# A change to a kernel

A Trainium2 kernel in raw Bass. Each change is traced through the code before it is run; then its result is given, and at the end why.

## The inputs

The reference program's inputs, by name, type and shape:

~~~text
x: float32 [2, 256, 512]
ctx_4096: float32 [2, 512, 512]
L0_attn_norm_w: float32 [512]
L0_attn_in_proj_w: float32 [18560, 512]
L0_attn_conv_w: float32 [10240, 4]
L0_attn_conv_b: float32 [10240]
L0_attn_dt_bias: float32 [128]
L0_attn_A_log: float32 [128]
L0_attn_Dp: float32 [128]
L0_attn_gnorm_w: float32 [8192]
L0_attn_out_proj_w: float32 [512, 8192]
L0_xattn_Wq: float32 [512, 512]
L0_xattn_Wk: float32 [512, 128]
L0_xattn_Wv: float32 [512, 128]
L0_xattn_Wo: float32 [512, 512]
L0_ffn_gate_w: float32 [513, 3]
L0_ffn_gate_b: float32 [3]
L0_ffn_w1: float32 [3, 512, 512]
L0_ffn_b1: float32 [3, 512]
L0_ffn_w2: float32 [3, 512, 512]
L0_ffn_b2: float32 [3, 512]
~~~

## The kernel

This version passes the check below. Parts that the changes do not touch are left out, as marked.

~~~python
from contextlib import ExitStack
import concourse.bass as bass
from concourse import mybir
ALU = mybir.AluOpType
ACT = mybir.ActivationFunctionType
AX = mybir.AxisListType
F32 = mybir.dt.float32
BF16 = mybir.dt.bfloat16
F32R = mybir.dt.float32r
P = 128
NB, SEQ, D = 2, 256, 512
T = NB * SEQ
TT = T // P
KD = D // P
HEADS, HD, GROUPS, NST = 128, 64, 8, 128
DIN = HEADS * HD
TILES = DIN // P
U = TILES // GROUPS
HG = HEADS // GROUPS
# ... lines 20 to 22 left out
EB = SEQ
CS = 512
# ... lines 25 to 29 left out
NE = 3
VIS = int(SEQ * 0.3)
SEL_B = 35
RING = 3
# ... lines 34 to 41 stand in the diff
    def tile(self, k):
        u = self.s - k
        if u >= 0:
            return (self.g, u) if self.new and u < U else None
        u += SLOTS
        return (self.before, u) if self.before is not None and u < U else None
WR = 3
def decoder_program(nc, A):
    with ExitStack() as ctx:
        x_acc = ctx.enter_context(nc.sbuf_tensor("x_acc", [P, TT, D], F32))
        early = EarlyInputs(nc, ctx)
# ... lines 53 to 58 left out
        at = 0
# ... lines 60 to 65 left out
def ssm_block(nc, A, x_acc, early):
    acs_rows = nc.dram_tensor("acs_rows", [HEADS, T], F32).ap()
    exp_acs = nc.dram_tensor("exp_acs", [HEADS, NB, P], F32).ap()
    with ExitStack() as ctx:
        def sb(name, shape, dt=F32):
            return ctx.enter_context(nc.sbuf_tensor(name, shape, dt))
        def sem(name):
            return ctx.enter_context(nc.semaphore(name))
        def bank(name):
            return ctx.enter_context(nc.psum_tensor(name, [P, 512], F32))
        proj_ps = [bank("proj_ps0"), bank("proj_ps1")]
        tr_ps = bank("tr_ps")
        y_ps = bank("y_ps")
        out_ps = [bank("out_ps%d" % t) for t in range(TT)]
        ident = sb("ident", [P, P])
        causal = sb("causal", [P, P])
        ones = sb("ones", [P, P])
        norm_w = sb("norm_w", [P, KD])
        conv_w = sb("conv_w", [P, TILES + 2 * GROUPS, KC])
        conv_b = sb("conv_b", [P, TILES + 2 * GROUPS])
        d_skip = sb("d_skip", [P, TILES])
        gnorm = sb("gnorm", [P, TILES])
        dt_bias = sb("dt_bias", [P, 1])
# ... lines 89 to 91 left out
        dt_tok = sb("dt_tok", [P, TT, HEADS])
        acs_tok = sb("acs_tok", [P, TT, HEADS])
        dtd_tok = sb("dtd_tok", [P, NB, HEADS])
# ... lines 95 to 105 left out
        m_mat = sb("m_mat", [P, HG, T])
        conv_acc = sb("conv_acc", [P, 2, T])
        hid = sb("hid", [P, 2, T])
        gate = sb("gate", [P, 2, T])
# ... lines 110 to 117 left out
        rstd_g = sb("rstd_g", [P, TT])
        minus_half = sb("minus_half", [P, 8])
        ss = sb("ss", [P, TT])
        rs = sb("rs", [P, TT])
        lead = sb("lead", [P, 8])
        lead_act = sb("lead_act", [P, 2])
        bn6 = sb("bn6", [P, TT, 6])
        mv = sb("mv", [P, TT, 2])
        a_neg = sb("a_neg", [P, 1])
        a_exp = sb("a_exp", [P, 1])
        x_norm = m_mat[:, 0:4, :]
        dt_u = m_mat[:, 4, :]
        dt_abs = m_mat[:, 5, :]
        dt_e = m_mat[:, 6, :]
        dt_den = m_mat[:, 7, :]
        dt_z = m_mat[:, 8, :]
        dt_z2 = m_mat[:, 9, :]
        dt_s = m_mat[:, 10, :]
        dtT = m_mat[:, 11, :]
        acs = m_mat[:, 12, :]
        decT = m_mat[:, 14, 0:NB * P]
        eT = m_mat[:, 14, NB * P:2 * NB * P]
        aT = m_mat[:, 15, :]
        sq_junk = y_tmp[:, 0, :]
# ... lines 142 to 148 stand in the diff
        e_loaded = [sem(f"e_loaded{i}") for i in range(2)]; off_mat_done = sem("off_mat_done"); wo_loaded = [sem(f"wo_loaded{i}") for i in range(2)]
        scratch_out = sem("scratch_out");
        act_step = sem("act_step"); vec_step = sem("vec_step"); pool_step = sem("pool_step")
        pe_step = sem("pe_step")
        proj_ready = sem("proj_ready"); exp_done = sem("exp_done")
        tap_done = sem("tap_done"); conv_step = sem("conv_step"); conv_done = sem("conv_done")
        hid_ready = sem("hid_ready"); gate_done = sem("gate_done")
        tr_ready = sem("tr_ready"); hc_done = sem("hc_done"); hcd_done = sem("hcd_done")
        cb_ready = sem("cb_ready"); cb_done = sem("cb_done"); m_done = sem("m_done")
        y_ready = sem("y_ready"); within_done = sem("within_done")
        y_hi_done = sem("y_hi_done"); y_lo_done = sem("y_lo_done"); gated = sem("gated"); sq_done = sem("sq_done")
        squared = sem("squared"); wo_hi_done = sem("wo_hi_done"); wo_lo_done = sem("wo_lo_done"); ss_ready = sem("ss_ready"); ms_done = sem("ms_done")
# ... lines 161 to 173 stand in the diff
            sp.dma_start(w_dt, A["w_dt"]).then_inc(s_wdt, 16)
            def load_w(g, j):
                sp.dma_start(w_raw[:, j % WR], A["w_main"][bass.ds(g * PAIRS + j, 1)].rearrange(
                    "a p j k o -> (a p) j k o")).then_inc(w_loaded[j % WR], 16)
            def load_rows(g, u):
                sp.dma_start(m_mat[:, 2 * u:2 * u + 2, :],
                             acs_rows[bass.ds(g * HG + 2 * u, 2)].unsqueeze(0).to_broadcast([P, 2, T])
                             ).then_inc(row_loaded[u], 16)
            def load_e(g, u):
                src = exp_acs[bass.ds(g * HG + 2 * u, 2)]
                sp.dma_start(off_mat[:, u % 2], src.unsqueeze(0).to_broadcast([P, 2, NB, P])
                             ).then_inc(e_loaded[u % 2], 16)
# ... lines 186 to 188 left out
            for j in range(WR):
                load_w(0, j)
            for dst, src in ((conv_w, "conv_w"), (conv_b, "conv_b"), (d_skip, "d_skip"),
                             (gnorm, "gnorm")):
                sp.dma_start(dst[:], A[src]).then_inc(s_chan, 16)
# ... lines 194 to 210 stand in the diff
                load_w(g, j)
            def refill_wo(g, q):
                sp.wait_ge(wo_lo_done, U * g + 2 * (q - 2) + 2)
                load_wo(g, q)
# ... lines 215 to 220 left out
            def slot(at, last=False):
                s, g = at.s, at.g
                if at.tile(3):
                    refill_tile(*at.tile(3), last)
                if s + 4 < PAIRS:
                    refill_w(g, s + 4)
                elif not last:
                    refill_w(g + 1, s + 4 - PAIRS)
                if s in (4, 6):
                    refill_wo(g, s // 2)
                elif s == 8 and not last:
# ... lines 232 to 238 stand in the diff
                for s in range(3, SLOTS):
                    slot(Slot(s, g))
                for s in range(3):
                    slot(Slot(s, g + 1, g))
            for name, dst in (("wk", early.wk), ("ctxT", early.ctxT), ("wv", early.wv), ("wq", early.wq)):
                sp.dma_start(dst, A[name]).then_inc(early.loaded, 16)
            for s in range(3, SLOTS):
                slot(Slot(s, GROUPS - 1), True)
            sp.wait_ge(vec_step, V["ln"])
        @block.gpsimd
        def _(pool):
            nc.gpsimd.memset(minus_half[:], -0.5).then_inc(pool_step, 1)
            pool.wait_ge(pool_step, 1)
            pool.wait_ge(vec_step, V["ms"])
# ... lines 253 to 279 left out
            def slot(at):
                if at.tile(3):
                    gated_y(*at.tile(3))
                if at.tile(2):
                    off_matrix(*at.tile(2))
                if at.tile(3):
                    low_y(*at.tile(3))
                    add_sq(*at.tile(3))
                if at.s == 2 and at.before is not None:
                    pool.wait_ge(ms_done, at.before + 1 + 1)
                    nc.gpsimd.tensor_tensor(rstd_g[:], mean_sq[:], minus_half[:, 0:TT], ALU.pow
                                            ).then_inc(rstd_ready, 1)
# ... lines 292 to 298 left out
            for s in range(CUT, SLOTS):
                slot(Slot(s, GROUPS - 1))
            for s in range(CUT):
                slot(Slot(s, GROUPS, GROUPS - 1, False))
            pool.wait_ge(vec_step, V["var"])
# ... lines 304 to 331 stand in the diff
            def split_hi(g, n):
                j = n // 2
                act.wait_ge(w_loaded[j % WR], 16 * (PAIRS // WR * g + j // WR + 1))
# ... lines 335 to 344 stand in the diff
            def tap_c(g):
# ... lines 346 to 361 stand in the diff
                if u >= 2:
                    act.wait_ge(out_step, (U - 1) * g + u - 1)
                nc.scalar.activation(wo_hi[:, u % 2, :], wo_raw[:, u // 2 % 2, u % 2, :], ACT.Copy,
                                     scale=gnorm[:, bass.ds(g * U + u, 1)]).then_inc(wo_hi_done, 1)
            def high_y(g, u):
# ... lines 367 to 369 left out
                nc.scalar.copy(y_hi[:, u % 2, :], y_tmp[:, u % 2, :]).then_inc(y_hi_done, 1)
            def square(g, u):
                act.wait_ge(gated, U * g + u + 1)
                act.wait_ge(sq_done, U * g + u + 1)
                nc.scalar.activation(sq[:], y_tmp[:, u % 2, :], ACT.Square).then_inc(squared, 1)
            def magnitudes(g, u):
# ... lines 376 to 393 stand in the diff
                    tap_b(g)
                elif one:
                    tap_hid(*one)
                if at.new and not (last and 2 * s + 3 >= HV):
                    split_hi(g, 2 * s + 3)
                if at.new and s == 1:
                    silu_bc(g, 1)
                if three:
# ... lines 402 to 419 stand in the diff
                if three:
                    square(*three)
# ... lines 422 to 444 stand in the diff
                for s in range(CUT):
                    slot(Slot(s, g + 1, g))
            for s in range(CUT, SLOTS):
# ... lines 448 to 451 left out
        def _(dve):
            n = [0]
            def step(ins, name=None, wait=True):
                n[0] += 1
                ins.then_inc(vec_step, 1)
                if name:
                    assert V[name] == n[0], (name, n[0])
# ... lines 459 to 506 stand in the diff
                                        ).then_inc(h_low, 1)
            def split_lo(g, n):
                dve.wait_ge(w_hi_done, HV * g + n + 1)
                nc.vector.tensor_tensor(w_lo[:, n % WR].rearrange("p k o -> p (k o)"),
# ... lines 511 to 519 stand in the diff
                        acc[:, :, k:], src[:, :, :SEQ - k], conv_w[:, col, KC - 1 - k], acc[:, :, k:],
# ... lines 521 to 535 stand in the diff
                    hc[:, u % 2].rearrange("p c (h d) -> p c h d", h=2),
                    tr_ps[:].rearrange("p (c h d) -> p c h d", c=TT, h=2),
                    dt_tok[:, :, bass.ds(g * HG + 2 * u, 2)].unsqueeze(3).to_broadcast([P, TT, 2, HD]),
                    ALU.mult).then_inc(hc_done, 1)
                nc.vector.tensor_tensor(
                    hcd[:, u % 2].rearrange("p b (h d) -> p b h d", h=2),
                    tr_ps[:].rearrange("p (c h d) -> p c h d", c=TT, h=2)[:, 0:TT:2],
                    dtd_tok[:, :, bass.ds(g * HG + 2 * u, 2)].unsqueeze(3).to_broadcast([P, NB, 2, HD]),
                    ALU.mult).then_inc(hcd_done, 1)
            def mix_head(g, h):
                dve.wait_ge(exp_done, U * g + h // 2 + 1)
                nc.vector.tensor_tensor(m_mat[:, h, :], m_mat[:, h, :], cb[:], ALU.mult).then_inc(m_done, 1)
            def within(g, u):
                dve.wait_ge(y_ready, U * g + u + 1)
                if u >= 2:
                    dve.wait_ge(y_lo_done, U * g + u - 1 + 1)
                    dve.wait_ge(squared, U * g + u - 1)
                nc.vector.scalar_tensor_tensor(y_tmp[:, u % 2, :], hid[:, u % 2, :],
                                               d_skip[:, bass.ds(g * U + u, 1)], y_ps[:], ALU.mult, ALU.add
                                               ).then_inc(within_done, 1)
            def low_wo(g, u):
                dve.wait_ge(wo_hi_done, U * g + u + 1)
                nc.vector.scalar_tensor_tensor(wo_lo[:, u % 2, :], wo_raw[:, u // 2 % 2, u % 2, :],
                                               gnorm[:, bass.ds(g * U + u, 1)], wo_hi[:, u % 2, :].bitcast(F32),
# ... lines 560 to 569 stand in the diff
                                        y_ps[:].rearrange("p (c t) -> p c t", c=TT),
                                        causal[:].unsqueeze(1).to_broadcast([P, TT, P]), ALU.mult
                                        ).then_inc(cb_done, 1)
            def off_terms(g):
                dve.wait_ge(cb_ready, 2 * g + 2)
                nc.vector.tensor_copy(cb_off[:], tr_ps[:, NB * P:2 * NB * P].rearrange("p (b t) -> p b t", b=NB)
                                      ).then_inc(cb_done, 1)
            def mean(g, new):
# ... lines 578 to 581 left out
                nc.vector.tensor_scalar(mean_sq[:], tr_ps[:, 0:TT], 1.0 / GCH, EPS, ALU.mult, ALU.add
                                        ).then_inc(ms_done, 1)
# ... lines 584 to 590 left out
            def slot(at, last=False):
# ... lines 592 to 621 left out
                if at.new and s in ODD_AT:
                    if s < CUT:
                        odd_dif(g, ODD_AT[s])
                    elif not last:
# ... lines 626 to 638 stand in the diff
                for s in range(CUT):
                    slot(Slot(s, g + 1, g))
            for s in range(CUT, SLOTS):
# ... lines 642 to 644 left out
            dve.wait_ge(out_added, TT * (GROUPS + 1))
            for t in range(TT):
                step(nc.vector.bn_stats(bn6[:, t, :], x_acc[:, t, :]), wait=t == TT - 1)
            for t in range(TT):
                step(nc.vector.bn_aggr(mv[:, t, :], bn6[:, t, :]), wait=t == TT - 1)
            step(nc.vector.tensor_scalar(ss[:], mv[:, :, 1], EPS, None, ALU.add), "var")
            dve.wait_ge(pool_step, 3)
            for t in range(TT):
                step(nc.vector.tensor_scalar(x_acc[:, t, :], x_acc[:, t, :], mv[:, t, 0:1], rs[:, t:t + 1],
                                             ALU.subtract, ALU.mult), "ln" if t == TT - 1 else None, wait=False)
        @block.tensor
        def _(pe):
# ... lines 657 to 709 stand in the diff
                    pe.wait_ge(within_done, U * before + U)
                for c in range(TT):
# ... lines 712 to 719 stand in the diff
                                           start=True, stop=True)
                ins.then_inc(cb_ready, 1)
            def transposes(g, u, before):
                if u:
# ... lines 724 to 730 stand in the diff
                pe.wait_ge(hid_ready, (U + 2) * g + 3 + u + 1)
                for c in range(TT):
                    cols = slice(c * P, (c + 1) * P)
                    ins = nc.tensor.transpose(tr_ps[:, cols], hid[:, u % 2, cols], ident[:])
                ins.then_inc(tr_ready, 1)
            def within(g, u):
                if u == 0:
                    pe.wait_ge(cb_done, 2 * g + 1)
# ... lines 739 to 741 left out
                pe.wait_ge(m_done, HG * g + 2 * u + 2)
                pe.wait_ge(off_mat_done, U * g + u + 1)
                pe.wait_ge(hcd_done, U * g + u + 1)
                for c in range(TT):
                    cols = slice(c * P, (c + 1) * P)
# ... lines 747 to 777 left out
            def slot(at):
                s, g = at.s, at.g
                if at.new:
                    project(g, 2 * s)
                if s == 2 and at.before is not None:
                    sums(at.before, at.new)
                if at.new and s == 2:
                    off_products(g)
                if at.new:
                    project(g, 2 * s + 1)
                if s == 3 and at.before is not None:
                    out_proj(at.before, U - 1)
                elif s != 2 and at.tile(4):
# ... lines 791 to 802 stand in the diff
                for s in range(CUT):
                    slot(Slot(s, g + 1, g))
            for s in range(CUT, SLOTS):
# ... lines 806 to 808 left out
def attention_ffn_block(nc, A, x_acc, early):
# ... lines 810 to 813 left out
    with ExitStack() as ctx:
        def sb(name, shape, dt=F32):
            return ctx.enter_context(nc.sbuf_tensor(name, shape, dt))
        def sem(name):
            return ctx.enter_context(nc.semaphore(name))
# ... lines 819 to 824 left out
        ident = sb("ident2", [P, P])
# ... lines 826 to 837 left out
        first = sb("first", [P, P])
# ... lines 839 to 859 left out
        var = sb("varb", [P, TT])
        rs = sb("rsb", [P, TT])
        minus_half = sb("minus_halfb", [P, 8])
        lead = sb("leadb", [P, 8])
# ... lines 864 to 874 left out
        coef = sb("coef", [P, TT, NE])
# ... lines 876 to 980 left out
        def _(act):
# ... lines 982 to 998 left out
            def exps(kv, n):
                act.wait_ge(sc_ready, 8 * kv + n + 1)
                nc.scalar.activation(probs[:, n % 2, :], sc_ps[n % 2][:].rearrange("p a k -> p (a k)"), ACT.Exp
                                     ).then_inc(probs_done, 1)
# ... lines 1003 to 1033 left out
        def _(dve):
# ... lines 1035 to 1043 left out
            for b in range(NB):
                cols = slice(b * CS, (b + 1) * CS)
# ... lines 1046 to 1191 left out
        def _(pe):
# ... lines 1193 to 1363 left out
            ins.then_inc(sel_ready, 1)
            pe.wait_ge(w2_in, 16)
            pe.wait_ge(chain, SEL_B)
            down(0)
# ... lines 1368 to 1375 stand in the diff
    import numpy as np
    import concourse.bacc as bacc
    from concourse.bass_utils import run_bass_kernel_spmd
# ... lines 1379 to 1393 left out
    parts["w_dt"] = weight_tiles(wi[2 * DIN + 2 * GROUPS * NST:])[0]
# ... lines 1395 to 1435 left out
~~~

## The check

Each version is built for the chip and then run in the instruction-level simulator with its race detector on. The run must end, and the outputs must be finite and agree with the reference within bounds. A version can fail by a data race, a semaphore race, a deadlock, NaN or inf, wrong values, a read of memory that it has not written, or a refusal by the build. The simulator fills memory that was never written with NaN and refuses most reads of bytes that still belong to an earlier tile.

## Change 1, to the kernel above

~~~diff
--- before.py
+++ after.py
@@ -34,8 +34,9 @@
 PAIRS = U + 1
 SLOTS = PAIRS
 CUT = 4
+LOG1P = (2.000000007681759, 0.6666632164138134, 0.400245952306249, 0.2796515774527401, 0.28157778365472114)
 ODD_AT = {4: 0, 5: 1, 6: 2, 7: 3, 8: 4, 0: 5, 1: 6, 2: 7}
-ABS_AT = {5: 0, 6: 1, 7: 2, 8: 3, 0: 4, 1: 5, 2: 6, 3: 7}
+ABS_AT = {5: (0,), 6: (1,), 7: (2,), 8: (3,), 1: (4, 5), 2: (6,), 3: (7,)}
 class Slot:
     def __init__(self, s, g, before=None, new=True):
         self.s, self.g, self.before, self.new = s, g, before, new
@@ -142,7 +143,7 @@
         w_dt = gate[:, 0, :].rearrange("p (k o) -> p k o", k=KD)
         hT = [conv_acc[:, 0, :], conv_acc[:, 1, :], hid[:, 0, :], hid[:, 1, :]]
         x_tok = wo_raw[:].rearrange("p a b d -> p (a b) d")
-        h_split = sem("h_split"); h_low = sem("h_low"); s_const = sem("s_const"); s_chan = sem("s_chan"); s_x = sem("s_x"); s_wdt = sem("s_wdt")
+        h_split = sem("h_split"); h_low = sem("h_low"); s_const = sem("s_const"); s_chan = sem("s_chan"); s_x = [sem(f"s_x{t}") for t in range(TT)]; s_wdt = sem("s_wdt")
         w_loaded = [sem(f"w_loaded{i}") for i in range(WR)]
         w_hi_done = sem("w_hi_done"); w_lo_done = sem("w_lo_done")
         row_loaded = [sem(f"row_loaded{u}") for u in range(U)]; dif_odd = sem("dif_odd"); abs_done = sem("abs_done")
@@ -161,13 +162,15 @@
         rstd_ready = sem("rstd_ready"); out_step = sem("out_step"); out_ready = sem("out_ready"); out_added = sem("out_added")
         block = ctx.enter_context(nc.Block())
         HV = 2 * PAIRS
+        first_ps = (proj_ps[0], proj_ps[1], out_ps[1], out_ps[2])
         def hid_half(u):
             return 2 + 2 * u
         def gate_half(u):
             return 3 + 2 * u
         @block.sync
         def _(sp):
-            sp.dma_start(x_tok[:], A["x"]).then_inc(s_x, 16)
+            for t in range(TT):
+                sp.dma_start(x_tok[:, t], A["x"][:, t]).then_inc(s_x[t], 16)
             for dst, src in ((ident, "ident"), (causal, "causal"), (norm_w, "norm_w"), (dt_bias, "dt_bias"),
                              (a_log, "a_log")):
                 sp.dma_start(dst[:], A[src]).then_inc(s_const, 16)
@@ -194,17 +197,23 @@
             sp.wait_ge(vec_step, V["x2"])
             load_wo(0, 0)
             load_wo(0, 1)
+            sp.wait_ge(w_lo_done, 2)
+            load_w(0, WR)
             sp.wait_ge(vec_step, V["acs"])
             sp.dma_start(acs_rows, acs).then_inc(scratch_out, 16)
+            sp.wait_ge(scratch_out, 16)
+            load_rows(0, 0)
             sp.wait_ge(act_step, S["eT"])
             sp.dma_start(exp_acs.rearrange("h b t -> h (b t)"), eT).then_inc(scratch_out, 16)
+            load_rows(0, 1)
             sp.wait_ge(scratch_out, 32)
+            load_e(0, 0)
+            load_rows(0, 2)
+            load_e(0, 1)
+            for u in range(3, 5):
+                load_rows(0, u)
             sp.wait_ge(vec_step, V["start"])
-            for u in range(4):
-                load_rows(0, u)
-            load_e(0, 0)
-            load_e(0, 1)
-            for u in range(4, U):
+            for u in range(5, U):
                 load_rows(0, u)
             def refill_w(g, j):
                 sp.wait_ge(w_lo_done, HV * g + 2 * (j - WR) + 2)
@@ -232,7 +241,6 @@
                     refill_wo(g + 1, 0)
                 elif s == 1 and at.before is not None:
                     refill_wo(g, 1)
-            refill_w(0, 3)
             for s in range(3):
                 slot(Slot(s, 0))
             with sp.Fori(0, GROUPS - 1) as g:
@@ -304,28 +312,16 @@
             nc.gpsimd.tensor_tensor(rs[:], ss[:], minus_half[:, 0:TT], ALU.pow).then_inc(pool_step, 1)
         @block.scalar
         def _(act):
-            act.wait_ge(s_x, 16)
+            act.wait_ge(vec_step, 1)
+            for k, s in enumerate((hid_ready, gate_done)):
+                nc.scalar.copy(lead_act[:, k:k + 1], ones[:, 0:1]).then_inc(s, 1)
             for t in range(TT):
+                act.wait_ge(s_x[t], 16)
                 nc.scalar.activation(sq_junk, x_tok[:, t, :], ACT.Square, accum_out=ss[:, t:t + 1]).then_inc(act_step, 1)
                 if t < TT - 1:
                     act.wait_ge(act_step, t + 1)
             act.wait_ge(s_const, 5 * 16)
             nc.scalar.activation(a_exp[:], a_log[:], ACT.Exp).then_inc(act_step, 1)
-            act.wait_ge(pe_step, E["dt"])
-            act.wait_ge(vec_step, V["u"])
-            nc.scalar.activation(dt_abs, dt_u, ACT.Abs).then_inc(act_step, 1)
-            act.wait_ge(act_step, 6)
-            nc.scalar.activation(dt_e, dt_abs, ACT.Exp, scale=-1.0).then_inc(act_step, 1)
-            act.wait_ge(vec_step, V["acs"])
-            for b in range(NB):
-                last = acs[:, b * EB + P - 1:b * EB + P]
-                nc.scalar.activation(decT[:, b * P:(b + 1) * P], acs[:, b * EB:b * EB + P], ACT.Exp, bias=last,
-                                     scale=-1.0).then_inc(act_step, 1)
-            nc.scalar.activation(eT.rearrange("p (b t) -> p b t", b=NB),
-                                 acs.rearrange("p (b t) -> p b t", b=NB)[:, :, P:2 * P], ACT.Exp).then_inc(act_step, 1)
-            act.wait_ge(s_chan, 4 * 16)
-            for k, s in enumerate((hid_ready, gate_done)):
-                nc.scalar.copy(lead_act[:, k:k + 1], ones[:, 0:1]).then_inc(s, 1)
             for k in range(KD):
                 act.wait_ge(vec_step, V["hT%d" % k])
                 nc.scalar.copy(h_hi[:, k, :], hT[k]).then_inc(h_split, 1)
@@ -335,10 +331,12 @@
                 act.wait_ge(proj_ready, HV * g + n + 1)
                 nc.scalar.copy(w_hi[:, n % WR].rearrange("p k o -> p (k o)"),
                                w_raw[:, j % WR, n % 2].rearrange("p k o -> p (k o)")).then_inc(w_hi_done, 1)
-            def tap(g, n, col, ps):
+            def tap(g, n, col, ps, acc=None):
                 act.wait_ge(proj_ready, HV * g + (hid_half(n - 2) if n >= 2 else n) + 1 + WR)
-                act.wait_ge(hid_ready, (U + 2) * g + max(n - 1, 0) + 1)
-                nc.scalar.activation(conv_acc[:, n % 2, :], ps[:], ACT.Identity, bias=conv_b[:, col],
+                if acc is None:
+                    act.wait_ge(hid_ready, (U + 2) * g + max(n - 1, 0) + 1)
+                    acc = conv_acc[:, n % 2, :]
+                nc.scalar.activation(acc, ps[:], ACT.Identity, bias=conv_b[:, col],
                                      scale=conv_w[:, col, KC - 1]).then_inc(tap_done, 1)
             def tap_b(g):
                 tap(g, 0, bass.ds(TILES + g, 1), proj_ps[0])
@@ -346,16 +344,18 @@
                 tap(g, 1, bass.ds(TILES + GROUPS + g, 1), proj_ps[1])
             def tap_hid(g, u):
                 tap(g, 2 + u, bass.ds(g * U + u, 1), proj_ps[0])
-            def silu(g, n, dst):
+            def silu(g, n, dst, acc=None):
                 act.wait_ge(conv_done, (U + 2) * g + n + 1 + 1)
-                nc.scalar.activation(dst, conv_acc[:, n % 2, :], ACT.Silu).then_inc(hid_ready, 1)
+                nc.scalar.activation(dst, conv_acc[:, n % 2, :] if acc is None else acc, ACT.Silu
+                                     ).then_inc(hid_ready, 1)
             def silu_bc(g, n):
                 silu(g, n, bT[:] if n == 0 else cT[:])
             def silu_hid(g, u):
                 silu(g, 2 + u, hid[:, u % 2, :])
-            def silu_gate(g, u):
+            def silu_gate(g, u, ps=None):
                 act.wait_ge(proj_ready, HV * g + gate_half(u) + 1 + WR)
-                nc.scalar.activation(gate[:, u % 2, :], proj_ps[1][:], ACT.Silu).then_inc(gate_done, 1)
+                nc.scalar.activation(gate[:, u % 2, :], (proj_ps[1] if ps is None else ps)[:], ACT.Silu
+                                     ).then_inc(gate_done, 1)
             def scale_wo(g, u):
                 if u % 2 == 0:
                     act.wait_ge(wo_loaded[u // 2 % 2], 16 * (2 * g + u // 4 + 1))
@@ -376,18 +376,54 @@
                 act.wait_ge(row_loaded[u], 16 * g + 16)
                 for c in range(TT):
                     cols = slice(c * P, (c + 1) * P)
-                    nc.scalar.activation(m_mat[:, 2 * u, cols], m_mat[:, 2 * u, cols], ACT.Abs, scale=-1.0,
-                                         bias=acs_tok[:, c, bass.ds(g * HG + 2 * u, 1)])
-                act.wait_ge(dif_odd, U * g + u + 1)
-                nc.scalar.activation(m_mat[:, 2 * u + 1, :], m_mat[:, 2 * u + 1, :], ACT.Abs).then_inc(abs_done, 1)
+                    ins = nc.scalar.activation(m_mat[:, 2 * u, cols], m_mat[:, 2 * u, cols], ACT.Abs, scale=-1.0,
+                                               bias=acs_tok[:, c, bass.ds(g * HG + 2 * u, 1)])
+                ins.then_inc(abs_done, 1)
             def exps(g, u):
                 act.wait_ge(abs_done, U * g + u + 1)
+                act.wait_ge(dif_odd, U * g + u + 1)
                 nc.scalar.activation(m_mat[:, 2 * u:2 * u + 2, :], m_mat[:, 2 * u:2 * u + 2, :], ACT.Exp, scale=-1.0
                                      ).then_inc(exp_done, 1)
-            act.wait_ge(vec_step, V["start"])
             for n in range(WR):
                 split_hi(0, n)
-            def slot(at, early_rows=False, last=False):
+            act.wait_ge(pe_step, E["dt"])
+            nc.scalar.activation(dt_abs, y_ps[:], ACT.Abs, bias=dt_bias[:]).then_inc(act_step, 1)
+            act.wait_ge(act_step, 6)
+            nc.scalar.activation(dt_e, dt_abs, ACT.Exp, scale=-1.0).then_inc(act_step, 1)
+            act.wait_ge(s_chan, 4 * 16)
+            act.wait_ge(h_low, KD)
+            tap_b(0)
+            split_hi(0, 3)
+            tap_c(0)
+            split_hi(0, 4)
+            tap(0, 2, slice(0, 1), first_ps[2], hid[:, 1, :])
+            split_hi(0, 5)
+            act.wait_ge(vec_step, V["acs"])
+            for b in range(NB):
+                last = acs[:, b * EB + P - 1:b * EB + P]
+                nc.scalar.activation(decT[:, b * P:(b + 1) * P], acs[:, b * EB:b * EB + P], ACT.Exp, bias=last,
+                                     scale=-1.0).then_inc(act_step, 1)
+            nc.scalar.activation(eT.rearrange("p (b t) -> p b t", b=NB),
+                                 acs.rearrange("p (b t) -> p b t", b=NB)[:, :, P:2 * P], ACT.Exp).then_inc(act_step, 1)
+            silu_bc(0, 0)
+            silu_gate(0, 0, first_ps[3])
+            split_hi(0, 6)
+            act.wait_ge(vec_step, V["start"])
+            magnitudes(0, 0)
+            silu_bc(0, 1)
+            tap_hid(0, 1)
+            magnitudes(0, 1)
+            silu(0, 2, hid[:, 0, :], hid[:, 1, :])
+            split_hi(0, 7)
+            split_hi(0, 8)
+            exps(0, 0)
+            exps(0, 1)
+            magnitudes(0, 2)
+            silu_gate(0, 1)
+            silu_hid(0, 1)
+            magnitudes(0, 3)
+            magnitudes(0, 4)
+            def slot(at, early=False, last=False):
                 s, g = at.s, at.g
                 one, three = at.tile(1), at.tile(3)
                 if at.new and s == 0:
@@ -402,18 +438,16 @@
                     high_y(*three)
                     scale_wo(*three)
                 if at.new and s == 0:
-                    if not early_rows:
-                        exps(g, 0)
-                        exps(g, 1)
+                    exps(g, 0)
+                    exps(g, 1)
                     tap_c(g)
                 elif one:
                     silu_gate(*one)
                 if at.new and not (last and 2 * s + 4 >= HV):
                     split_hi(g, 2 * s + 4)
                 if at.new and s == 0:
-                    if not early_rows:
-                        exps(g, 2)
-                        exps(g, 3)
+                    exps(g, 2)
+                    exps(g, 3)
                     silu_bc(g, 0)
                 elif one:
                     silu_hid(*one)
@@ -422,23 +456,17 @@
                 if at.new and s == 4:
                     for u in range(4, U):
                         exps(g, u)
-                if at.new and s in ABS_AT and not early_rows:
-                    if s < CUT:
-                        magnitudes(g, ABS_AT[s])
-                    elif not last:
-                        magnitudes(g + 1, ABS_AT[s])
-            slot(Slot(0, 0), True)
-            for u in range(2):
+                if at.new and not early:
+                    for u in ABS_AT.get(s, ()):
+                        if s < CUT:
+                            magnitudes(g, u)
+                        elif not last:
+                            magnitudes(g + 1, u)
+            slot(Slot(3, 0), True)
+            exps(0, 2)
+            exps(0, 3)
+            for u in range(5, U):
                 magnitudes(0, u)
-            for u in range(2):
-                exps(0, u)
-            for u in range(2, 5):
-                magnitudes(0, u)
-            slot(Slot(1, 0))
-            for u in range(2, 4):
-                exps(0, u)
-            slot(Slot(2, 0))
-            slot(Slot(3, 0))
             with act.Fori(0, GROUPS - 1) as g:
                 for s in range(CUT, SLOTS):
                     slot(Slot(s, g))
@@ -459,48 +487,22 @@
                 if wait:
                     dve.wait_ge(vec_step, n[0])
             step(nc.vector.memset(ones[:], 1.0))
+            nc.vector.memset(rstd_g[:], 0.0).then_inc(out_added, TT)
+            for k, s in enumerate((conv_done, ms_done, y_lo_done)):
+                nc.vector.memset(lead[:, k:k + 1], 0.0).then_inc(s, 1)
+            nc.vector.memset(lead[:, 6:7], 0.0).then_inc(proj_ready, WR)
+            nc.vector.memset(lead[:, 7:8], 0.0).then_inc(sq_done, 1)
             dve.wait_ge(act_step, 4)
             step(nc.vector.tensor_scalar(ss[:], ss[:], 1.0 / D, EPS, ALU.mult, ALU.add), "ms")
             dve.wait_ge(pool_step, 2)
             for t in range(TT):
                 step(nc.vector.tensor_scalar(x_norm[:, t, :], x_tok[:, t, :], rs[:, t:t + 1], None, ALU.mult),
                      "xn" if t == TT - 1 else None, wait=t == TT - 1)
-            step(nc.vector.tensor_scalar(x_acc[:], x_tok[:], 2.0, None, ALU.mult), "x2")
             dve.wait_ge(s_const, 5 * 16)
             for k in range(KD):
                 dve.wait_ge(pe_step, k + 1)
-                step(nc.vector.tensor_scalar(hT[k], proj_ps[k % 2][:], norm_w[:, k:k + 1], None, ALU.mult),
+                step(nc.vector.tensor_scalar(hT[k], out_ps[k][:], norm_w[:, k:k + 1], None, ALU.mult),
                      "hT%d" % k)
-            dve.wait_ge(pe_step, E["dt"])
-            step(nc.vector.tensor_scalar(dt_u, proj_ps[0][:], dt_bias[:], None, ALU.add), "u")
-            dve.wait_ge(act_step, 7)
-            step(nc.vector.tensor_scalar(dt_den, dt_e, 2.0, None, ALU.add))
-            step(nc.vector.reciprocal(dt_den, dt_den))
-            step(nc.vector.tensor_tensor(dt_z, dt_e, dt_den, ALU.mult))
-            step(nc.vector.tensor_tensor(dt_z2, dt_z, dt_z, ALU.mult))
-            step(nc.vector.tensor_scalar(dt_s, dt_z2, 2.0 / 17, None, ALU.mult))
-            for k in range(15, 1, -2):
-                step(nc.vector.scalar_tensor_tensor(dt_s, dt_s, 2.0 / k, dt_z2, ALU.add, ALU.mult))
-            step(nc.vector.scalar_tensor_tensor(dt_s, dt_s, 2.0, dt_z, ALU.add, ALU.mult))
-            step(nc.vector.scalar_tensor_tensor(dtT, dt_u, 0.0, dt_s, ALU.max, ALU.add), "dtT")
-            dve.wait_ge(act_step, 5)
-            step(nc.vector.tensor_scalar(a_neg[:], a_exp[:], -1.0, None, ALU.mult))
-            step(nc.vector.tensor_scalar(aT, dtT, a_neg[:], None, ALU.mult))
-            for c in range(TT):
-                step(nc.vector.tensor_tensor_scan(acs[:, c * P:(c + 1) * P], ones[:], aT[:, c * P:(c + 1) * P],
-                                                  0.0, ALU.mult, ALU.add), "acs" if c == TT - 1 else None)
-            dve.wait_ge(pe_step, E["dt_tr"])
-            step(nc.vector.tensor_copy(dt_tok[:], tr_ps[:].rearrange("p (c h) -> p c h", c=TT)))
-            dve.wait_ge(pe_step, E["acs_tr"])
-            step(nc.vector.tensor_copy(acs_tok[:], out_ps[0][:].rearrange("p (c h) -> p c h", c=TT)))
-            dve.wait_ge(pe_step, E["dec_tr"])
-            step(nc.vector.tensor_tensor(dtd_tok[:], y_ps[:, 0:NB * P].rearrange("p (b h) -> p b h", b=NB),
-                                         dt_tok[:, 0:TT:2, :], ALU.mult), "start")
-            nc.vector.memset(rstd_g[:], 0.0).then_inc(out_added, TT)
-            for k, s in enumerate((conv_done, ms_done, y_lo_done)):
-                nc.vector.memset(lead[:, k:k + 1], 0.0).then_inc(s, 1)
-            nc.vector.memset(lead[:, 6:7], 0.0).then_inc(proj_ready, WR)
-            nc.vector.memset(lead[:, 7:8], 0.0).then_inc(sq_done, 1)
             for k in range(KD):
                 dve.wait_ge(h_split, k + 1)
                 nc.vector.tensor_tensor(h_lo[:, k, :], hT[k], h_hi[:, k, :].bitcast(F32), ALU.subtract
@@ -511,9 +513,9 @@
                                         w_raw[:, n // 2 % WR, n % 2].rearrange("p k o -> p (k o)"),
                                         w_hi[:, n % WR].rearrange("p k o -> p (k o)").bitcast(F32), ALU.subtract
                                         ).then_inc(w_lo_done, 1)
-            def conv(g, n, col, ps, between=None):
+            def conv(g, n, col, ps, acc=None):
                 dve.wait_ge(tap_done, (U + 2) * g + n + 1)
-                acc = conv_acc[:, n % 2, :].rearrange("p (b t) -> p b t", b=NB)
+                acc = (conv_acc[:, n % 2, :] if acc is None else acc).rearrange("p (b t) -> p b t", b=NB)
                 src = ps[:].rearrange("p (b t) -> p b t", b=NB)
                 for k in range(1, KC):
                     ins = nc.vector.scalar_tensor_tensor(
@@ -521,15 +523,13 @@
                         ALU.mult, ALU.add)
                     if k < KC - 1:
                         ins.then_inc(conv_step, 1)
-                        if between and k == 1:
-                            between()
                         dve.wait_ge(conv_step, (KC - 2) * ((U + 2) * g + n) + k)
                     else:
                         ins.then_inc(conv_done, 1)
-            def conv_bc(g, n, between=None):
-                conv(g, n, bass.ds(TILES + GROUPS * n + g, 1), proj_ps[n], between)
-            def conv_hid(g, u, between=None):
-                conv(g, 2 + u, bass.ds(g * U + u, 1), proj_ps[0], between)
+            def conv_bc(g, n):
+                conv(g, n, bass.ds(TILES + GROUPS * n + g, 1), proj_ps[n])
+            def conv_hid(g, u):
+                conv(g, 2 + u, bass.ds(g * U + u, 1), proj_ps[0])
             def to_tokens(g, u):
                 dve.wait_ge(tr_ready, U * g + u + 1)
                 nc.vector.tensor_tensor(
@@ -560,10 +560,11 @@
                                                ALU.mult, ALU.subtract).then_inc(wo_lo_done, 1)
             def odd_dif(g, u):
                 dve.wait_ge(row_loaded[u], 16 * g + 16)
-                row = m_mat[:, 2 * u + 1, :].rearrange("p (c t) -> p c t", c=TT)
-                nc.vector.tensor_tensor(row, row,
-                                        acs_tok[:, :, bass.ds(g * HG + 2 * u + 1, 1)].to_broadcast([P, TT, P]),
-                                        ALU.subtract).then_inc(dif_odd, 1)
+                for c in range(TT):
+                    row = m_mat[:, 2 * u + 1, c * P:(c + 1) * P]
+                    ins = nc.vector.tensor_scalar(row, row, acs_tok[:, c, bass.ds(g * HG + 2 * u + 1, 1)], 0.0,
+                                                  ALU.subtract, ALU.max)
+                ins.then_inc(dif_odd, 1)
             def pair_terms(g):
                 dve.wait_ge(cb_ready, 2 * g + 1)
                 nc.vector.tensor_tensor(cb[:].rearrange("p (c t) -> p c t", c=TT),
@@ -626,13 +627,57 @@
                         odd_dif(g + 1, ODD_AT[s])
             for first in range(WR):
                 split_lo(0, first)
+            step(nc.vector.tensor_scalar(x_acc[:], x_tok[:], 2.0, None, ALU.mult), "x2")
+            dve.wait_ge(pe_step, E["dt"])
+            step(nc.vector.tensor_scalar(dt_u, y_ps[:], dt_bias[:], None, ALU.add), "u")
+            dve.wait_ge(act_step, 7)
+            step(nc.vector.tensor_scalar(dt_den, dt_e, 2.0, None, ALU.add))
+            step(nc.vector.reciprocal(dt_den, dt_den))
+            step(nc.vector.tensor_tensor(dt_z, dt_e, dt_den, ALU.mult))
+            step(nc.vector.tensor_tensor(dt_z2, dt_z, dt_z, ALU.mult))
+            step(nc.vector.tensor_scalar(dt_s, dt_z2, LOG1P[-1], None, ALU.mult))
+            for coef in LOG1P[-2:0:-1]:
+                step(nc.vector.scalar_tensor_tensor(dt_s, dt_s, coef, dt_z2, ALU.add, ALU.mult))
+            step(nc.vector.scalar_tensor_tensor(dt_s, dt_s, LOG1P[0], dt_z, ALU.add, ALU.mult))
+            step(nc.vector.scalar_tensor_tensor(dtT, dt_u, 0.0, dt_s, ALU.max, ALU.add), "dtT")
+            dve.wait_ge(act_step, 5)
+            step(nc.vector.tensor_scalar(a_neg[:], a_exp[:], -1.0, None, ALU.mult))
+            step(nc.vector.tensor_scalar(aT, dtT, a_neg[:], None, ALU.mult))
+            for c in range(TT):
+                step(nc.vector.tensor_tensor_scan(acs[:, c * P:(c + 1) * P], ones[:], aT[:, c * P:(c + 1) * P],
+                                                  0.0, ALU.mult, ALU.add), "acs" if c == TT - 1 else None)
+            split_lo(0, 3)
+            dve.wait_ge(pe_step, E["dt_tr"])
+            step(nc.vector.tensor_copy(dt_tok[:], tr_ps[:].rearrange("p (c h) -> p c h", c=TT)))
+            dve.wait_ge(pe_step, E["acs_tr"])
+            step(nc.vector.tensor_copy(acs_tok[:], out_ps[0][:].rearrange("p (c h) -> p c h", c=TT)))
+            dve.wait_ge(pe_step, E["dec_tr"])
+            step(nc.vector.tensor_tensor(dtd_tok[:], y_ps[:, 0:NB * P].rearrange("p (b h) -> p b h", b=NB),
+                                         dt_tok[:, 0:TT:2, :], ALU.mult), "start")
             dve.wait_ge(s_chan, 4 * 16)
-            for u in range(5):
+            conv_bc(0, 0)
+            split_lo(0, 4)
+            conv_bc(0, 1)
+            odd_dif(0, 0)
+            split_lo(0, 5)
+            conv(0, 2, slice(0, 1), first_ps[2], acc=hid[:, 1, :])
+            split_lo(0, 6)
+            odd_dif(0, 1)
+            pair_terms(0)
+            off_terms(0)
+            mix_head(0, 0)
+            mix_head(0, 1)
+            to_tokens(0, 0)
+            conv_hid(0, 1)
+            split_lo(0, 7)
+            split_lo(0, 8)
+            odd_dif(0, 2)
+            odd_dif(0, 3)
+            to_tokens(0, 1)
+            odd_dif(0, 4)
+            slot(Slot(3, 0))
+            for u in range(5, U):
                 odd_dif(0, u)
-            slot(Slot(0, 0))
-            slot(Slot(1, 0))
-            slot(Slot(2, 0))
-            slot(Slot(3, 0))
             with dve.Fori(0, GROUPS - 1) as g:
                 for s in range(CUT, SLOTS):
                     slot(Slot(s, g))
@@ -657,53 +702,35 @@
             pe.wait_ge(vec_step, V["xn"])
             pe.wait_ge(s_const, 5 * 16)
             for k in range(KD):
-                if k >= 2:
-                    pe.wait_ge(vec_step, V["hT%d" % (k - 2)])
                 for t in range(TT):
-                    ins = nc.tensor.transpose(proj_ps[k % 2][:, t * P:(t + 1) * P],
-                                              x_norm[:, t, k * P:(k + 1) * P], ident[:])
+                    ins = nc.tensor.transpose(out_ps[k][:, t * P:(t + 1) * P], x_norm[:, t, k * P:(k + 1) * P],
+                                              ident[:])
                 ins.then_inc(pe_step, 1)
-            pe.wait_ge(vec_step, V["hT%d" % (KD - 1)])
             pe.wait_ge(s_wdt, 16)
             for k in range(KD):
-                ins = nc.tensor.matmul(proj_ps[0][:], w_dt[:, k, :], hT[k], start=k == 0, stop=k == KD - 1)
+                pe.wait_ge(vec_step, V["hT%d" % k])
+                ins = nc.tensor.matmul(y_ps[:], w_dt[:, k, :], hT[k], start=k == 0, stop=k == KD - 1)
             ins.then_inc(pe_step, 1)
-            pe.wait_ge(vec_step, V["dtT"])
-            for c in range(TT):
-                ins = nc.tensor.transpose(tr_ps[:, c * P:(c + 1) * P], dtT[:, c * P:(c + 1) * P], ident[:])
-            ins.then_inc(pe_step, 1)
-            pe.wait_ge(vec_step, V["acs"])
-            for c in range(TT):
-                ins = nc.tensor.transpose(out_ps[0][:, c * P:(c + 1) * P], acs[:, c * P:(c + 1) * P], ident[:])
-            ins.then_inc(pe_step, 1)
-            pe.wait_ge(act_step, 9)
-            for b in range(NB):
-                ins = nc.tensor.transpose(y_ps[:, b * P:(b + 1) * P], decT[:, b * P:(b + 1) * P], ident[:])
-            ins.then_inc(pe_step, 1)
-            pe.wait_ge(vec_step, V["start"])
-            pe.wait_ge(h_low, KD)
-            pe.wait_ge(s_chan, 4 * 16)
-            def project(g, n, ks=range(KD)):
-                ps = proj_ps[n % 2]
-                if 0 in ks:
-                    pe.wait_ge(w_lo_done, HV * g + n + 1)
-                    if n == 0:
-                        pe.wait_ge(conv_done, (U + 2) * g + 1)
-                    elif n == 1:
-                        pe.wait_ge(gate_done, U * g + 1)
-                    elif n == 3:
-                        pe.wait_ge(conv_done, (U + 2) * g + 2 + 1)
-                    elif n % 2:
-                        pe.wait_ge(gate_done, U * g + (n - 3) // 2 + 1)
-                    else:
-                        u = (n - 2) // 2
-                        pe.wait_ge(conv_done, (U + 2) * g + (u + 2 if u else 1) + 1)
-                for k in ks:
+            def products(ps, n):
+                for k in range(KD):
                     for i, (w, h) in enumerate(((w_hi, h_hi), (w_hi, h_lo), (w_lo, h_hi))):
                         ins = nc.tensor.matmul(ps[:], w[:, n % WR, k, :], h[:, k, :], start=k == 0 and i == 0,
                                                stop=k == KD - 1 and i == 2)
-                if KD - 1 in ks:
-                    ins.then_inc(proj_ready, 1)
+                ins.then_inc(proj_ready, 1)
+            def project(g, n):
+                pe.wait_ge(w_lo_done, HV * g + n + 1)
+                if n == 0:
+                    pe.wait_ge(conv_done, (U + 2) * g + 1)
+                elif n == 1:
+                    pe.wait_ge(gate_done, U * g + 1)
+                elif n == 3:
+                    pe.wait_ge(conv_done, (U + 2) * g + 2 + 1)
+                elif n % 2:
+                    pe.wait_ge(gate_done, U * g + (n - 3) // 2 + 1)
+                else:
+                    u = (n - 2) // 2
+                    pe.wait_ge(conv_done, (U + 2) * g + (u + 2 if u else 1) + 1)
+                products(proj_ps[n % 2], n)
             def pair_products(g, before):
                 pe.wait_ge(hid_ready, (U + 2) * g + 2 + 1)
                 if before is not None:
@@ -712,8 +739,9 @@
                     cols = slice(c * P, (c + 1) * P)
                     ins = nc.tensor.matmul(y_ps[:, cols], bT[:, cols], cT[:, cols], start=True, stop=True)
                 ins.then_inc(cb_ready, 1)
-            def off_products(g):
-                pe.wait_ge(hcd_done, U * g + 1)
+            def off_products(g, first=False):
+                if not first:
+                    pe.wait_ge(hcd_done, U * g + 1)
                 for b in range(NB):
                     early_s, late_t = slice(b * EB, b * EB + P), slice(b * EB + P, (b + 1) * EB)
                     ins = nc.tensor.matmul(tr_ps[:, (NB + b) * P:(NB + b + 1) * P], bT[:, early_s], cT[:, late_t],
@@ -724,7 +752,7 @@
                     pe.wait_ge(hcd_done, U * g + u)
                 elif before is not None:
                     pe.wait_ge(hcd_done, U * before + U)
-                if u == 1:
+                if u == 1 or before is None:
                     pe.wait_ge(cb_done, 2 * g + 2)
                     if before is not None:
                         pe.wait_ge(ms_done, before + 1 + 1)
@@ -791,12 +819,41 @@
                     out_proj(*at.tile(4))
                 if at.tile(2):
                     within(*at.tile(2))
+                if at.new and s == 1:
+                    pair_products(g, at.before)
                 if at.tile(1):
                     transposes(*at.tile(1), at.before)
-                if at.new and s == 1:
-                    pair_products(g, at.before)
-            for s in range(CUT):
-                slot(Slot(s, 0))
+            pe.wait_ge(h_low, KD)
+            for n in range(WR):
+                pe.wait_ge(w_lo_done, n + 1)
+                products(first_ps[n], n)
+            pe.wait_ge(vec_step, V["dtT"])
+            for c in range(TT):
+                ins = nc.tensor.transpose(tr_ps[:, c * P:(c + 1) * P], dtT[:, c * P:(c + 1) * P], ident[:])
+            ins.then_inc(pe_step, 1)
+            pe.wait_ge(vec_step, V["acs"])
+            for c in range(TT):
+                ins = nc.tensor.transpose(out_ps[0][:, c * P:(c + 1) * P], acs[:, c * P:(c + 1) * P], ident[:])
+            ins.then_inc(pe_step, 1)
+            pe.wait_ge(act_step, S["eT"] - 1)
+            for b in range(NB):
+                ins = nc.tensor.transpose(y_ps[:, b * P:(b + 1) * P], decT[:, b * P:(b + 1) * P], ident[:])
+            ins.then_inc(pe_step, 1)
+            pe.wait_ge(w_lo_done, 4)
+            products(first_ps[3], 3)
+            pe.wait_ge(w_lo_done, 5)
+            pe.wait_ge(conv_done, 1 + 1)
+            products(proj_ps[0], 4)
+            pe.wait_ge(vec_step, V["start"])
+            pair_products(0, None)
+            off_products(0, True)
+            pe.wait_ge(w_lo_done, 6)
+            pe.wait_ge(conv_done, 2 + 1)
+            products(proj_ps[1], 5)
+            transposes(0, 0, None)
+            within(0, 0)
+            transposes(0, 1, None)
+            slot(Slot(3, 0))
             with pe.Fori(0, GROUPS - 1) as g:
                 for s in range(CUT, SLOTS):
                     slot(Slot(s, g))
@@ -1368,8 +1425,8 @@
             up(2)
             down(1)
             down(2)
-V = {"ms": 2, "xn": 6, "x2": 7, "hT0": 8, "hT1": 9, "hT2": 10, "hT3": 11, "u": 12, "dtT": 26, "acs": 32,
-     "start": 35, "var": 44, "ln": 48}
+V = {"ms": 2, "xn": 6, "hT0": 7, "hT1": 8, "hT2": 9, "hT3": 10, "x2": 11, "u": 12, "dtT": 22, "acs": 28,
+     "start": 31, "var": 40, "ln": 44}
 S = {"eT": 10}
 E = {"dt": 5, "dt_tr": 6, "acs_tr": 7, "dec_tr": 8}
 def kernel(**inputs):
~~~

### Trace

1. Hunks in order.
- Constants: `LOG1P`, regrouped `ABS_AT`.
- `s_x` becomes four semaphores; `first_ps` names proj_ps[0], proj_ps[1], out_ps[1], out_ps[2].
- SP: x loads per token tile, `load_w(0, 3)` earlier, `load_rows`/`load_e` earlier, `refill_w(0,3)` removed.
- ACT: leads first, `dt_abs` taken from y_ps, taps with `acc`, `magnitudes` only for even rows, unrolled start.
- DVE: leads early, hT from out_ps, x2 later, polynomial from `LOG1P`, `odd_dif` with a clamp, unrolled start.
- PE: transposes to out_ps, dt product to y_ps, `products`, unrolled start.
- `V` renumbered.

2. vec_step counts. ones 1, ms 2, xn 3 to 6, hT 7 to 10, x2 11, u 12. den, reciprocal, z, z2 and the first dt_s are 13 to 17. `LOG1P[-2:0:-1]` is indices 3, 2, 1, so 18 to 20; then 21, and dtT 22. a_neg 23, aT 24, scans 25 to 28, three copies to 31, bn 32 to 39, var 40, ln 44. All match `V`. act_step: squares 4, a_exp 5, dt_abs 6, dt_e 7, decT 8 and 9, eT 10. This matches `S`.

3. Polynomial. z = e/(2+e) lies in (0, 1/3], and log(1+e) = 2z + (2/3)z^3 + 0.4z^5 + ... The Horner steps end with `LOG1P[0]` times dt_z. The coefficients fit that series, so dtT stays a softplus.

4. x_tok overwritten too soon? `load_wo(0, 0)` writes wo_raw, which is x_tok, after `vec_step, V["x2"]` = 11, past the last x_tok read. Each Square waits for its own `s_x[t]`. Closed.

5. Do the early rows overwrite live scratch? At V["acs"] = 28, rows 0 to 3 (x_norm) are dead since hT; 4 to 9 (dt_u to dt_z2) are dead since dtT = 22, and dt_abs was consumed before act_step 7. Rows 10 to 15, with dtT, acs, decT, eT and aT, belong to u = 5 to 7 and still wait for "start". acs_rows is read after scratch_out 16, with one DMA then outstanding; exp_acs after 32. No overlap.

6. hT aliases conv_acc and hid. Before `tap_b(0)`, ACT waits `pe_step, E["dt"]` and `h_low, KD`, so the PE and DVE reads of hT are done. The third tap goes to hid[1], which is then dead; `silu(0, 2, hid[:, 0, :], hid[:, 1, :])` reads it before `silu_hid(0, 1)` writes it. conv_acc[1] is reused by `tap_hid(0, 1)` after `silu_bc(0, 1)`, through hid_ready 3.

7. Can the start deadlock? proj_ready leads with 3. Products 0, 1, 2 raise it to 4, 5, 6, which release tap_b, split_hi 3, tap_c, split_hi 4, the third tap and split_hi 5. ACT then waits acs = 28; DVE reaches it using act_step 7, issued earlier on ACT. `split_lo(0, 3)` needs w_hi_done 4, already issued. decT gives act_step 9, PE gives dec_tr, DVE reaches 31. Product 3 makes proj_ready 7, for `silu_gate(0, 0)` and split_hi 6. Product 4 waits conv_done 2 (lead plus conv 0); product 5 waits 3. split_hi 8 needs proj_ready 9, from product 5, which needs no later ACT work except hid_ready 3 via `pair_products`, already given by `silu_bc(0, 1)`. Weight pair 3 has `load_w(0, WR)` after w_lo_done 2; pair 4 has the SP slot's refill after 4. `mix_head(0, 0)` waits exps(0, 0), which needs dif_odd 1, issued before on DVE. No cycle is visible.

8. PSUM banks. out_ps[0] takes acs transposes after hT0 was read. out_ps[1] and out_ps[2] are written after h_low 4. tr_ps cols 256 to 511 are written by off_products after start. `transposes(0, 0, None)` waits cb_done 2, so off_terms has read them.

9. Bank y_ps: ACT `activation(dt_abs, y_ps[:], ACT.Abs, bias=dt_bias[:])` and DVE `tensor_scalar(dt_u, y_ps[:], ...)` both wait only for `E["dt"]`. Nothing orders these two reads. The Trainium skill's PSUM page says a ScalarE read against a VectorE read of one bank and quadrant collides on silicon. They touch no data in conflict as memory accesses, and DVE usually has the x2 step in front. Whether the check's detector counts read against read is not shown. This remains a possible B.

10. abs_done and exps. `exps(g, u)` now waits both abs_done and dif_odd. Even rows: Abs of (−row + acs_s), four chunks, in queue order on ACT (the skill calls that queue strict FIFO), increment on the last. Even values are |acs_s − acs_t|, then `ACT.Exp, scale=-1.0` gives exp(−|difference|).

11. Odd rows. Formerly the DVE subtract was followed by `ACT.Abs` on row 2u+1; that Abs is removed. What replaces it? `ins = nc.vector.tensor_scalar(row, row, acs_tok[...], 0.0, ALU.subtract, ALU.max)`: max(acs_t − acs_s, 0), with t along the free axis and s the partition. Is this the magnitude where it matters?

12. Sign of acs. a_neg = −exp(a_log), negative; dtT is softplus, positive; so aT is negative and the scan with ones makes acs fall along each chunk. Axes: `matmul(y_ps[:, cols], bT[:, cols], cT[:, cols])` puts the B token s on partitions and the C token t on the free axis; the causal mask must keep s ≤ t. For s ≤ t, acs_t − acs_s ≤ 0. Example: acs_s = −1, acs_t = −3: the difference is −2, max with 0 gives 0, Exp gives 1. The old path gave |−2| = 2 and exp(−2) = 0.135.

13. Could the other half rescue it? Where s > t the clamp returns the true positive difference, but cb is masked to zero there. So every kept entry off the diagonal has factor 1 in each odd head, 64 of 128 heads, in all groups, startup and loop alike. The even heads keep their decay, so the two paths disagree. All values are finite: exp of a number ≤ 0.

14. Legality of the new operand: acs_tok[:, c, one column] is a [P, 1] pointer scalar, 0.0 an immediate, and the pointer scalar and the rows are both fp32 in SBUF. Each chunk is in place; the increment rides on the last of four. Nothing there would stop the run earlier.

15. Weighing. Certain on every schedule: the lost decay of the odd heads inside the within-chunk term, summing up to 128 undamped tokens. The y_ps double read is only a possible objection. The forecast is a run that finishes with finite but wrong outputs.

Verdict before the run: it gives wrong values (chance of passing: 4 in 100).

### Result

The version failed with a data race.

~~~text
PsumBankConflict: PSUM bank conflict (core 0): DVE READ(y_ps) and the earlier Activation READ(y_ps) both use PSUM bank 3, partitions 0-31, and nothing orders them: the earlier instruction is Activation instruction #15 and engine DVE is only synchronized with Activation instructions through #14.
Prior Instruction I-666 : ACT Activation wait:S[pe_step]>=5 out=[dt.float32@m_mat_set+2560:[[8192, 128], [1, 512]]] in=[dt.float32@y_ps_set:[[512, 128], [1, 512]], dt.float32@dt_bias_set:[[1, 128], [1, 1]], 1, 0] func=ActivationFunctionType.Abs  update:S[act_step]++1
Current Instruction I-1690 : DVE TensorScalarPtr wait:S[pe_step]>=5 out=[dt.float32@m_mat_set+2048:[[8192, 128], [1, 512]]] in=[dt.float32@y_ps_set:[[512, 128], [1, 512]], dt.float32@dt_bias_set:[[1, 128], [1, 1]]] op0=AluOpType.add reverse0=False op1=AluOpType.bypass reverse1=False apply_transpose=False is_tensor_scalar_addr=False is_scalar_tensor_tensor=False is_tensor_tensor_scan=False negate_second_output=False  update:S[vec_step]++1
~~~

## Trying a fix

Step 9 names this fault: I-666 (`dt_abs`) and I-1690 (`dt_u`) both read y_ps, bank 3, after only pe_step 5. DVE must wait for act_step 6. Steps 11 to 13 find a second fault, still hidden: the odd rows need `max(row, acs_s) - row`.

~~~diff
--- before.py
+++ after.py
@@ -563,6 +563,6 @@
                 for c in range(TT):
                     row = m_mat[:, 2 * u + 1, c * P:(c + 1) * P]
-                    ins = nc.vector.tensor_scalar(row, row, acs_tok[:, c, bass.ds(g * HG + 2 * u + 1, 1)], 0.0,
-                                                  ALU.subtract, ALU.max)
+                    ins = nc.vector.scalar_tensor_tensor(
+                        row, row, acs_tok[:, c, bass.ds(g * HG + 2 * u + 1, 1)], row, ALU.max, ALU.subtract)
                 ins.then_inc(dif_odd, 1)
             def pair_terms(g):
@@ -630,4 +630,5 @@
             step(nc.vector.tensor_scalar(x_acc[:], x_tok[:], 2.0, None, ALU.mult), "x2")
             dve.wait_ge(pe_step, E["dt"])
+            dve.wait_ge(act_step, 6)
             step(nc.vector.tensor_scalar(dt_u, y_ps[:], dt_bias[:], None, ALU.add), "u")
             dve.wait_ge(act_step, 7)
~~~

The sixth act_step increment is `dt_abs`, which needs nothing from `dt_u`, so the wait orders the two reads without a cycle and leaves every count alone. In the odd rows, s ≤ t now gives acs_s − acs_t and masked entries give 0, so Exp stays within 1 and the decay returns. The operand form is the one `conv` uses. The main risk is another unordered access in the new start, or an error in a left-out line. Chance of passing: 77 in 100.

The patched version failed with a data race.

~~~text
RaceCondition: Single-core race (core 0)
READ(cb) without proper synchronization with prior op WRITE(cb) which is DVE instruction #66, but this READ is only synchronized with DVE instructions through #60.
Prior Instruction I-1774 : DVE TensorTensor wait:S[cb_ready]>=1 out=[dt.float32@cb_set:[[512, 128], [1, 512]]] in=[dt.float32@y_ps_set:[[512, 128], [1, 512]], dt.float32@causal_set:[[128, 128], [0, 4], [1, 128]]] op=AluOpType.mult  update:S[cb_done]++1
Current Instruction I-1778 : DVE TensorTensor wait:S[exp_done]>=1 out=[dt.float32@m_mat_set:[[8192, 128], [1, 512]]] in=[dt.float32@m_mat_set:[[8192, 128], [1, 512]], dt.float32@cb_set:[[512, 128], [1, 512]]] op=AluOpType.mult  update:S[m_done]++1
~~~

### A second try, on top of the first

The first try's race on y_ps is gone, and another that it hid now shows; the odd-row repair is not yet judged, since the run stops before any comparison. I-1774 is `pair_terms(0)`, which writes cb as DVE instruction #66 and raises cb_done. I-1778 is `mix_head(0, 0)`, which reads cb while synchronized only through #60. Its one wait, exp_done 1, leads back to `odd_dif(0, 0)`, earlier than `pair_terms(0)`. The unrolled start set this off: it lacks the wait for cb_done that DVE's `slot` has between `pair_terms` and the mixes, and `to_tokens(0, 0)`, whose tr_ready follows the cb_done 2 wait in `transposes(0, 0, None)`, stands after the two mixes. DVE must wait for its own write. A wait for cb_done 2 counts both increments so far, from `pair_terms` and `off_terms`, and covers `mix_head(0, 1)` and later readers too.

~~~diff
--- before.py
+++ after.py
@@ -667,4 +667,5 @@
             pair_terms(0)
             off_terms(0)
+            dve.wait_ge(cb_done, 2)
             mix_head(0, 0)
             mix_head(0, 1)
~~~

Both cb_done increments come from earlier instructions on DVE, whose cb_ready counts PE gives without `mix_head`, so the wait cannot close a cycle. The next cb_done increment belongs to group 1 and follows the wait, so no uncounted one races with it. No count changes. The remaining risk is a further unordered pair in the unrolled start or in `slot(Slot(3, 0))`, whose DVE lines are partly left out, and the values, which no run has compared yet. Chance of passing: 72 in 100.

The patched version passed the check.

The pass confirms that both races are gone, in the check only, since the patched version was not run on a chip. No run tested the odd rows alone. The wait for cb_done 2 also counts `off_terms`, which writes no cb, so 1 would do; the overlap of the two y_ps reads is given up. "DVE must wait for act_step 6" is too strong: ACT could wait for `V["u"]` instead. So is "the odd rows need": the absolute difference taken before the change would serve as well. "leads back to `odd_dif(0, 0)`" falls short: `silu(0, 2, ...)` waits for `conv(0, 2, ...)`, later, yet before `pair_terms(0)`.

## Why change 1 failed

The Trainium skill's PSUM page decides the first case: ScalarE and VectorE reads of one bank and quadrant raise `PSUM_COLLISION` and mostly return wrong data when they overlap. Before the change ACT took Abs of `dt_u` in SBUF, after `V["u"]`. The second rule, from its VectorE page: queue order does not make a same-engine read after a write safe. One intervening operation cured the measured case, and `off_terms` intervenes here, so a stale read of `cb` on a chip is not shown.

The trace in hindsight. Step 9 found the exact pair and the missing order, then set it aside: "Whether the check's detector counts read against read is not shown." That sentence is true of the printed check, which names data races but not bank conflicts. Yet the page that the step cites counts reads against reads as an error, so the missing order was reason enough to expect a failure here. Step 9 also leaned on DVE having x2 in front; timing is not an order. Step 15 therefore ranked the fault that was reported as "only a possible objection", and its forecast of a run that finishes was false.

Steps 11 to 13 describe a fault in the values that is real by the code: with falling `acs` the clamp erases the odd heads' decay. The contents of `causal` and part of `within` on PE are left out, so this rests on a mask that keeps s ≤ t. The run shown with the clamp in place stopped before any comparison. The patched version forms `max(row, acs_s) - row` instead and passed.

Step 7 followed `mix_head(0, 0)` through `exps(0, 0)` to `dif_odd` 1 in search of a cycle, and no step asked what orders its read of `cb` after `pair_terms(0)`. A search for cycles does not answer that: the start could finish and still read `cb` unordered.

To carry over. When a change moves an operand from SBUF back to its PSUM source, list every engine that now touches that bank and find what orders each two accesses by different engines to one quadrant of it, directly or through other waits, reads against reads included. A shared wait on the producer orders neither reader against the other. When a change unrolls a loop's start, also find for each read the wait that covers its write, on the same engine too.
